# A change to a kernel

A Trainium2 kernel in Tile for eight cores. Each change is traced through the code before it is run; then its result is given, and at the end why.

## The inputs

From the reference program:

~~~python
kernel_name = 'mk_flamingo_gated_d1_seqx_r4_1dc17b'
~~~

The reference program's inputs, by name, type and shape, before any split over the cores:

~~~text
x: bfloat16 [4, 1024, 256]
ctx_1024: bfloat16 [4, 77, 256]
g_xattn: bfloat16 [1]
g_ffn: bfloat16 [1]
L0_xattn_Wq: bfloat16 [256, 256]
L0_xattn_bq: bfloat16 [256]
L0_xattn_Wk: bfloat16 [256, 256]
L0_xattn_bk: bfloat16 [256]
L0_xattn_Wv: bfloat16 [256, 256]
L0_xattn_bv: bfloat16 [256]
L0_xattn_Wo: bfloat16 [256, 256]
L0_xattn_bo: bfloat16 [256]
L0_ffn_w_router: bfloat16 [256, 8]
L0_ffn_w1: bfloat16 [8, 256, 1024]
L0_ffn_b1: bfloat16 [8, 1024]
L0_ffn_w2: bfloat16 [8, 1024, 256]
L0_ffn_b2: bfloat16 [8, 256]
~~~

## The kernel

This version passes the check below.

~~~python
import numpy as np
import ml_dtypes
from concourse import mybir, bass
from concourse.libnrt import PhysicalAddress, get_dma_mask_from_physical, logical_to_physical_core_id
F32 = mybir.dt.float32
BF = mybir.dt.bfloat16
I32 = mybir.dt.int32
U32 = mybir.dt.uint32
AF = mybir.ActivationFunctionType
ALU = mybir.AluOpType
AX = mybir.AxisListType
NG = 2
TT = 2
G = 256
CAP = 256
R = 5
def input_shard_spec():
    return {
        "x": (("core_a", "core_b"), "hbm", None),
        "ctx_1024": (("core_a", "core_b"), None, None),
    }
def _consts():
    ident = np.eye(128, dtype=np.float32)
    iota1 = np.tile(np.arange(1, 257, dtype=np.float32), (128, 1))
    tri = np.triu(np.ones((128, 128), np.float32), 1)
    ones = np.ones((128, 128), np.float32)
    mk = (np.arange(128)[:, None] // 16 == np.arange(8)[None, :]).astype(np.float32)
    r = np.arange(640)
    head = np.where(r < 616, r // 77, -1)
    mv = (head[:, None] == np.arange(128)[None, :] // 16).astype(np.float32)
    md = (head[:, None] == np.arange(8)[None, :]).astype(np.float32)
    mvo = np.concatenate([mv, md], 1).reshape(5, 128, 136).transpose(1, 0, 2).reshape(128, 680)
    i8 = np.tile(np.arange(8, dtype=np.float32), (128, 1))
    rest = np.concatenate([iota1, tri, ones, mvo, i8], 1)
    return np.concatenate([ident, mk], 1).astype(ml_dtypes.bfloat16), rest.astype(ml_dtypes.bfloat16)
def kernel(tc, ins, outs):
    nc = tc.nc
    V = nc.vector
    S = nc.scalar
    T = nc.tensor
    PL = nc.gpsimd
    out = outs[0]
    ET = mybir.EngineType
    id_np, rest_np = _consts()
    id_d = nc.inline_tensor(id_np, "k_ident")
    rest_d = nc.inline_tensor(rest_np, "k_rest")
    CW = rest_np.shape[1]
    with (
        tc.sbuf_pool(name="sb", bufs=1) as sb,
        tc.sbuf_pool(name="rot", bufs=2) as rot,
        tc.sbuf_pool(name="rot3", bufs=4) as rot3,
        tc.psum_pool(name="ps", bufs=1) as ps,
    ):
        banks = [ps.tile([128, 512], F32, name=f"bk{i}") for i in range(8)]
        use = {"list": list(range(8)), "i": 0}
        def phase(lst):
            use["list"], use["i"] = lst, 0
        def view(b, shape, dt):
            n = int(np.prod(shape[1:]))
            ap = banks[b][:] if dt == F32 else banks[b][:].bitcast(dt)
            ap = ap[:, 0:n]
            return ap.rearrange("p (a b) -> p a b", a=shape[1]) if len(shape) == 3 else ap
        def pb(shape, dt):
            b = use["list"][use["i"] % len(use["list"])]
            use["i"] += 1
            return view(b, shape, dt)
        zb = sb.tile([128, 512], BF, name="zb")
        V.memset(zb[:], 0.0)
        for _ in range(8):
            T.matmul(banks[7][:], lhsT=zb[:, 0:128], rhs=zb[:], start=True, stop=True)
        x_sb = sb.tile([128, 4, 256], BF, name="x_sb")
        xv = ins["x"][:, :, :].flatten().rearrange("(p t f) -> p t f", p=128, t=4)
        wnat = {}
        for nm in ("Wk", "Wq", "Wv", "Wo"):
            wnat[nm] = sb.tile([128, 2, 256], BF, name=f"{nm}_nat")
        def ldw(nm, eng):
            eng.dma_start(out=wnat[nm][:], in_=ins[f"L0_xattn_{nm}"][:, :].rearrange("(a p) f -> p a f", p=128))
        brow = sb.tile([8, 128], BF, name="brow")
        brow_src = {}
        def ldb(i, eng):
            nm = ("bq", "bk", "bv", "bo")[i]
            eng.dma_start(out=brow[2 * i : 2 * i + 2, :], in_=ins[f"L0_xattn_{nm}"][:].rearrange("(a p) -> a p", a=2))
        c1_sb = sb.tile([128, 136], BF, name="c1_sb")
        ctx_sb = sb.tile([77, 256], BF, name="ctx_sb")
        c_sb = sb.tile([128, CW], BF, name="c_sb")
        g_b = sb.tile([128, 2], BF, name="g_b")
        bo_b = sb.tile([128, 256], BF, name="bo_b")
        wr = sb.tile([128, 2, 8], BF, name="wr")
        nc.scalar.dma_start(out=c1_sb[:], in_=id_d[:, :])
        nc.sync.dma_start(out=x_sb[:, 0:2, :], in_=xv[:, 0:2, :])
        ldb(1, PL)
        nc.scalar.dma_start(out=ctx_sb[:], in_=ins["ctx_1024"][0, :, :])
        ldw("Wk", nc.sync)
        ldb(0, PL)
        ldw("Wq", nc.scalar)
        ldb(2, PL)
        ldb(3, PL)
        ldw("Wv", nc.sync)
        nc.scalar.dma_start(out=c_sb[:], in_=rest_d[:, :])
        nc.sync.dma_start(out=x_sb[:, 2:4, :], in_=xv[:, 2:4, :])
        PL.dma_start(out=g_b[:, 0:1], in_=ins["g_xattn"][:].partition_broadcast(128))
        PL.dma_start(out=g_b[:, 1:2], in_=ins["g_ffn"][:].partition_broadcast(128))
        ldw("Wo", nc.sync)
        nc.sync.dma_start(out=wr[:], in_=ins["L0_ffn_w_router"][:, :].rearrange("(a p) f -> p a f", p=128))
        nc.sync.dma_start(out=bo_b[:], in_=ins["L0_xattn_bo"][:].partition_broadcast(128))
        ident = c1_sb[:, 0:128]
        mk = c1_sb[:, 128:136]
        kblk = sb.tile([128, 2, 640], BF, name="kblk")
        ctxr = sb.tile([128, 2, 640], BF, name="ctxr")
        b1p = sb.tile([128, 1024], BF, name="b1p")
        b2p = sb.tile([128, 256], BF, name="b2p")
        PL.memset(ctxr[:, :, 616:640], 0.0)
        PL.memset(kblk[:, :, 616:640], 0.0)
        PL.memset(b1p[:], 0.0)
        PL.memset(b2p[:], 0.0)
        nc.sync.dma_start(out=b1p[0:8, :], in_=ins["L0_ffn_b1"][:, :])
        nc.sync.dma_start(out=b2p[0:8, :], in_=ins["L0_ffn_b2"][:, :])
        w1 = []
        w2 = []
        for e in range(8):
            a = sb.tile([128, 2, 1024], BF, name=f"w1_{e}")
            nc.sync.dma_start(out=a[:], in_=ins["L0_ffn_w1"][e, :, :].rearrange("(a p) f -> p a f", p=128))
            b = sb.tile([128, 8, 256], BF, name=f"w2_{e}")
            nc.sync.dma_start(out=b[:], in_=ins["L0_ffn_w2"][e, :, :].rearrange("(a p) f -> p a f", p=128))
            w1.append(a)
            w2.append(b)
        o = 0
        iota1 = c_sb[:, o : o + 256]; o += 256
        tri = c_sb[:, o : o + 128]; o += 128
        ones = c_sb[:, o : o + 128]; o += 128
        mvo = c_sb[:, o : o + 680].rearrange("p (r f) -> p r f", r=5); o += 680
        iota8 = c_sb[:, o : o + 8]; o += 8
        xg = [sb.tile([128, 2, CAP], BF, name=f"xg{i}") for i in range(2)]
        hT = [sb.tile([128, 8, CAP], BF, name=f"hT{i}") for i in range(2)]
        oT = [sb.tile([128, 2, CAP], BF, name=f"oT{i}") for i in range(2)]
        every = sb.tile([128, 8, 1024], BF, name="every")
        def fills():
            for tl in oT:
                PL.memset(tl[:], 0.0)
        wT = {nm: sb.tile([128, 2, 256], BF, name=f"{nm}T") for nm in ("Wk", "Wv", "Wq", "Wo")}
        def wtrans(nm):
            pt = pb([128, 2, 256], BF)
            for k in range(2):
                for a in range(2):
                    T.transpose(pt[:, k, a * 128 : (a + 1) * 128], wnat[nm][:, a, k * 128 : (k + 1) * 128], ident)
            S.copy(wT[nm][:], pt[:])
        x1 = sb.tile([128, 4, 256], F32, name="x1")
        xp = sb.tile([128, 4, 256], F32, name="xp")
        xn2b = sb.tile([128, 4, 256], BF, name="xn2b")
        P = sb.tile([128, 4, 8, CAP], BF, name="P")
        fin = sb.tile([128, 4, 256], BF, name="fin")
        cnt = sb.tile([1, NG, 16], I32, name="cnt")
        st = {}
        gf = sb.tile([128, 2], F32, name="gf")
        tgx = gf[:, 0:1]
        tgf = gf[:, 1:2]
        bf32 = sb.tile([128, 8], F32, name="bf32")
        bcol = sb.tile([128, 8], BF, name="bcol")
        vo = sb.tile([128, 2, R, 136], BF, name="vo")
        def prep_g():
            V.tensor_scalar(gf[:], g_b[:], 40.0, None, ALU.min)
            S.activation(gf[:], gf[:], AF.Exp, scale=2.0)
            V.tensor_scalar(gf[:], gf[:], 1.0, None, ALU.add)
            V.reciprocal(gf[:], gf[:])
            V.tensor_scalar(gf[:], gf[:], -2.0, 1.0, ALU.mult, ALU.add)
        mhalf = sb.tile([128, TT], F32, name="mhalf")
        V.memset(mhalf[:], -0.5)
        def rstd_pool(var, tag):
            y = rot.tile([128, TT], F32, name=f"y{tag}")
            V.tensor_scalar(y[:], var, 1e-5, None, ALU.add)
            PL.tensor_tensor(y[:], y[:], mhalf[:], ALU.pow)
            return y
        def prep_ctx():
            pt = pb([128, 2, 128], BF)
            for k in range(2):
                T.transpose(pt[:, k, 0:77], ctx_sb[:, k * 128 : (k + 1) * 128], ident[0:77, 0:77])
            for k in range(2):
                V.tensor_copy(
                    ctxr[:, k, 0:616].rearrange("p (h t) -> p h t", h=8),
                    pt[:, k, 0:77].unsqueeze(1).to_broadcast([128, 8, 77]),
                )
        def prep_bias():
            pt = pb([128, 8], BF)
            T.transpose(pt[:], brow[:], ident[0:8, 0:8])
            S.copy(bf32[:], pt[:])
            S.copy(bcol[:], pt[:])
        def prep_k():
            kps = pb([128, 2, 128], F32)
            for a in range(2):
                for k in range(2):
                    T.matmul(kps[:, a, 0:77], lhsT=wT["Wk"][:, k, a * 128 : (a + 1) * 128], rhs=ctxr[:, k, 0:77], start=(k == 0), stop=(k == 1))
            for a in range(2):
                V.scalar_tensor_tensor(
                    kblk[:, a, 0:616].rearrange("p (h t) -> p h t", h=8),
                    kps[:, a, 0:77].unsqueeze(1).to_broadcast([128, 8, 77]),
                    bf32[:, 2 + a : 3 + a],
                    mk.unsqueeze(2).to_broadcast([128, 8, 77]),
                    ALU.add, ALU.mult,
                )
        def prep_v(a):
            for r0, rn in ((0, 4), (4, 1)):
                vps = pb([128, 4, 128], F32)
                for r in range(r0, r0 + rn):
                    for k in range(2):
                        T.matmul(vps[:, r - r0, :], lhsT=ctxr[:, k, r * 128 : (r + 1) * 128], rhs=wT["Wv"][:, k, a * 128 : (a + 1) * 128], start=(k == 0), stop=(k == 1))
                V.tensor_tensor(vo[:, a, r0 : r0 + rn, 0:128], vps[:, 0:rn, :], mvo[:, r0 : r0 + rn, 0:128], ALU.mult)
        def prep_c():
            cps = pb([128, 256], F32)
            for k in range(2):
                T.matmul(cps[:], lhsT=bcol[:, 4 + k : 5 + k].to_broadcast([128, 128]), rhs=wT["Wo"][:, k, :], start=(k == 0), stop=(k == 1))
            crow = sb.tile([128, 256], F32, name="crow")
            V.tensor_tensor(crow[:], cps[:], bo_b[:], ALU.add)
            PL.tensor_scalar(crow[:], crow[:], tgx, None, ALU.mult)
            for t in range(4):
                PL.tensor_tensor(xp[:, t, :], crow[:], x_sb[:, t, :], ALU.add)
        worh = sb.tile([128, 2, 8], BF, name="worh")
        worl = sb.tile([128, 2, 8], BF, name="worl")
        swr = sb.tile([128, 8], F32, name="swr")
        cwr = sb.tile([128, 8], F32, name="cwr")
        def prep_r1():
            rps = pb([128, 4, 8], F32)
            for j in range(2):
                for k in range(2):
                    T.matmul(rps[:, j, :], lhsT=wnat["Wo"][:, k, j * 128 : (j + 1) * 128], rhs=wr[:, k, :], start=(k == 0), stop=(k == 1))
            worf = sb.tile([128, 2, 8], F32, name="worf")
            V.tensor_scalar(worf[:], rps[:, 0:2, :], tgx, None, ALU.mult)
            V.tensor_copy(worh[:], worf[:])
            V.tensor_tensor(worl[:], worf[:], worh[:], ALU.subtract)
        def prep_r2():
            rps2 = pb([128, 3, 8], F32)
            for k in range(2):
                T.matmul(rps2[:, 0, :], lhsT=ones, rhs=wr[:, k, :], start=(k == 0), stop=(k == 1))
            for k in range(2):
                T.matmul(rps2[:, 1, :], lhsT=bcol[:, 6 + k : 7 + k].to_broadcast([128, 128]), rhs=wr[:, k, :], start=(k == 0), stop=(k == 1))
            for k in range(2):
                for i, w in enumerate((worh, worl)):
                    T.matmul(rps2[:, 2, :], lhsT=bcol[:, 4 + k : 5 + k].to_broadcast([128, 128]), rhs=w[:, k, :], start=(k == 0 and i == 0), stop=(k == 1 and i == 1))
            cw0 = sb.tile([128, 8], F32, name="cw0")
            V.tensor_copy(swr[:], rps2[:, 0, :])
            V.tensor_copy(cw0[:], rps2[:, 1, :])
            V.scalar_tensor_tensor(cwr[:], cw0[:], tgx, rps2[:, 2, :], ALU.mult, ALU.add)
        def a_ln(g):
            t0 = g * TT
            stt = rot.tile([128, TT, 6], F32, name="st")
            mv = rot.tile([128, TT, 2], F32, name="mv")
            for t in range(TT):
                V.bn_stats(stt[:, t, :], x_sb[:, t0 + t, :])
                V.bn_aggr(mv[:, t, :], stt[:, t, :])
            rs = rstd_pool(mv[:, :, 1], "a")
            xn = rot.tile([128, TT, 256], BF, name="xn")
            for t in range(TT):
                V.tensor_scalar(xn[:, t, :], x_sb[:, t0 + t, :], mv[:, t, 0:1], rs[:, t : t + 1], ALU.subtract, ALU.mult)
            st["xn", g] = xn
        def a_q(g):
            xn = st["xn", g]
            xnT = rot.tile([128, 2, G], BF, name="xnT")
            pt = pb([128, 2, G], BF)
            for k in range(2):
                for t in range(TT):
                    T.transpose(pt[:, k, t * 128 : (t + 1) * 128], xn[:, t, k * 128 : (k + 1) * 128], ident)
            V.tensor_copy(xnT[:], pt[:])
            qT = rot.tile([128, 2, G], BF, name="qT")
            qps = pb([128, 2, G], F32)
            for a in range(2):
                for k in range(2):
                    T.matmul(qps[:, a, :], lhsT=wT["Wq"][:, k, a * 128 : (a + 1) * 128], rhs=xnT[:, k, :], start=(k == 0), stop=(k == 1))
            V.tensor_scalar(qT[:, 0, :], qps[:, 0, :], bf32[:, 0:1], None, ALU.add)
            S.activation(qT[:, 1, :], qps[:, 1, :], AF.Identity, bias=bf32[:, 1:2])
            st["qT", g] = qT
            st["E", g] = rot.tile([128, 10, G], BF, name="E")
        def a_s(g, j):
            qT = st["qT", g]
            E = st["E", g]
            sp = pb([128, 2, G], F32)
            for i in range(2):
                a, r = divmod(2 * j + i, 5)
                T.matmul(sp[:, i, :], lhsT=kblk[:, a, r * 128 : (r + 1) * 128], rhs=qT[:, a, :], start=True, stop=True)
            ab = rot.tile([128, 2, G], F32, name="ab")
            if j in (1, 3):
                S.activation(ab[:], sp[:], AF.Abs)
            else:
                V.tensor_scalar(ab[:].bitcast(I32), sp[:].bitcast(I32), 0x7FFFFFFF, None, ALU.bitwise_and)
            S.activation(E[:, 2 * j : 2 * j + 2, :], ab[:], AF.Exp, scale=0.25)
        def a_xT(g):
            t0 = g * TT
            xT = rot.tile([128, 2, G], BF, name="xT")
            pt = pb([128, 2, G], BF)
            for k in range(2):
                for t in range(TT):
                    T.transpose(pt[:, k, t * 128 : (t + 1) * 128], x_sb[:, t0 + t, k * 128 : (k + 1) * 128], ident)
            S.copy(xT[:], pt[:])
            st["xT", g] = xT
        def a_av(g):
            E = st["E", g]
            at = rot.tile([128, TT, 256], BF, name="at")
            for t in range(TT):
                av = pb([128, 2, 136], F32)
                for a in range(2):
                    for r in range(R):
                        T.matmul(av[:, a, :], lhsT=E[:, a * 5 + r, t * 128 : (t + 1) * 128], rhs=vo[:, a, r, :], start=(r == 0), stop=(r == 4))
                rd = rot.tile([128, 2, 8], F32, name="rd")
                V.reciprocal(rd[:], av[:, :, 128:136])
                V.tensor_tensor(
                    at[:, t, :].rearrange("p (a h d) -> p a h d", a=2, h=8),
                    av[:, :, 0:128].rearrange("p a (h d) -> p a h d", h=8),
                    rd[:].unsqueeze(3).to_broadcast([128, 2, 8, 16]),
                    ALU.mult,
                )
            st["at", g] = at
        def a_o(g):
            t0 = g * TT
            at = st["at", g]
            xT = st["xT", g]
            atT = rot.tile([128, 2, G], BF, name="atT")
            pt = pb([128, 2, G], BF)
            for k in range(2):
                for t in range(TT):
                    T.transpose(pt[:, k, t * 128 : (t + 1) * 128], at[:, t, k * 128 : (k + 1) * 128], ident)
            V.tensor_copy(atT[:], pt[:])
            op = pb([128, TT, 256], F32)
            for t in range(TT):
                for k in range(2):
                    T.matmul(op[:, t, :], lhsT=atT[:, k, t * 128 : (t + 1) * 128], rhs=wT["Wo"][:, k, :], start=(k == 0), stop=(k == 1))
            lp = pb([128, TT, 8], F32)
            for t in range(TT):
                ts = slice(t * 128, (t + 1) * 128)
                mm = [(xT, wr), (atT, worh), (atT, worl)]
                for i, (l_, r_) in enumerate(mm):
                    for k in range(2):
                        T.matmul(lp[:, t, :], lhsT=l_[:, k, ts], rhs=r_[:, k, :], start=(i == 0 and k == 0), stop=(i == 2 and k == 1))
            V.scalar_tensor_tensor(x1[:, t0 : t0 + TT, :], op[:], tgx, xp[:, t0 : t0 + TT, :], ALU.mult, ALU.add)
            u = rot.tile([128, TT, 8], F32, name="u")
            V.tensor_tensor(u[:], lp[:], cwr[:].unsqueeze(1).to_broadcast([128, TT, 8]), ALU.add)
            st["u", g] = u
        def a_ln2(g):
            t0 = g * TT
            st2 = rot.tile([128, TT, 6], F32, name="st2")
            mv2 = rot.tile([128, TT, 2], F32, name="mv2")
            for t in range(TT):
                V.bn_stats(st2[:, t, :], x1[:, t0 + t, :])
                V.bn_aggr(mv2[:, t, :], st2[:, t, :])
            rs2 = rstd_pool(mv2[:, :, 1], "b")
            nm2 = rot.tile([128, TT], F32, name="nm2")
            V.tensor_scalar(nm2[:], mv2[:, :, 0], -1.0, None, ALU.mult)
            st["rs2", g] = rs2
            st["nm2", g] = nm2
            st["mv2", g] = mv2
        def a_router1(g):
            t0 = g * TT
            u, nm2, rs2, mv2 = (st[k, g] for k in ("u", "nm2", "rs2", "mv2"))
            m8 = rot.tile([128, TT, 8], F32, name="m8")
            i8 = rot.tile([128, TT, 8], U32, name="i8")
            d = rot.tile([128, TT, 8], F32, name="d")
            for t in range(TT):
                V.scalar_tensor_tensor(u[:, t, :], swr[:], nm2[:, t : t + 1], u[:, t, :], ALU.mult, ALU.add)
                V.max(m8[:, t, :], u[:, t, :])
                V.max_index(i8[:, t, :], m8[:, t, :], u[:, t, :])
                V.tensor_scalar(d[:, t, :], u[:, t, :], m8[:, t, 0:1], rs2[:, t : t + 1], ALU.subtract, ALU.mult)
            ea = rot.tile([128, TT, 8], F32, name="ea")
            th = rot.tile([128, TT, 8], F32, name="th")
            S.activation(th[:], d[:], AF.Tanh, scale=0.5)
            ix = rot.tile([128, TT, 2], F32, name="ix")
            V.tensor_copy(ix[:], i8[:, :, 0:2])
            mask = rot.tile([128, TT, 8], BF, name="mask")
            m2 = rot.tile([128, TT, 8], BF, name="m2")
            for t in range(TT):
                V.tensor_scalar(m2[:, t, :], iota8, ix[:, t, 1:2], None, ALU.is_equal)
                V.scalar_tensor_tensor(mask[:, t, :], iota8, ix[:, t, 0:1], m2[:, t, :], ALU.is_equal, ALU.add)
            pp = pb([128, TT + 1, 8], F32)
            T.matmul(pp[:, 0, :], lhsT=tri, rhs=mask[:, 0, :], start=True, stop=True)
            T.matmul(pp[:, 1, :], lhsT=ones, rhs=mask[:, 0, :], start=True, stop=False)
            T.matmul(pp[:, 1, :], lhsT=tri, rhs=mask[:, 1, :], start=False, stop=True)
            T.matmul(pp[:, 2, :], lhsT=ones, rhs=mask[:, 0, :], start=True, stop=False)
            T.matmul(pp[:, 2, :], lhsT=ones, rhs=mask[:, 1, :], start=False, stop=True)
            V.tensor_scalar(xn2b[:, t0, :], x1[:, t0, :], mv2[:, 0, 0:1], rs2[:, 0:1], ALU.subtract, ALU.mult)
            V.tensor_scalar(xn2b[:, t0 + 1, :], x1[:, t0 + 1, :], mv2[:, 1, 0:1], rs2[:, 1:2], ALU.subtract, ALU.mult)
            pos = rot.tile([128, TT, 8], F32, name="pos")
            V.scalar_tensor_tensor(pos[:], pp[:, 0:TT, :], 1.0, mask[:], ALU.add, ALU.mult)
            V.tensor_scalar(cnt[0:1, g, 0:8], pp[0:1, TT, :], 1.0, None, ALU.max)
            V.tensor_scalar(cnt[0:1, g, 8:16], pp[0:1, TT, :], 128.0, None, ALU.max)
            st["pos", g] = pos
            eb = rot.tile([128, TT, 8], F32, name="eb")
            V.tensor_scalar(eb[:], th[:], -1.0, 1.0, ALU.mult, ALU.add)
            V.reciprocal(eb[:], eb[:])
            V.scalar_tensor_tensor(ea[:], th[:], 1.0, eb[:], ALU.add, ALU.mult)
            sm = rot.tile([128, TT], F32, name="sm")
            V.tensor_reduce(sm[:], ea[:], AX.X, ALU.add)
            V.reciprocal(sm[:], sm[:])
            V.tensor_scalar(sm[:], sm[:], tgf, None, ALU.mult)
            gate = rot.tile([128, TT, 8], BF, name="gate")
            for t in range(TT):
                V.scalar_tensor_tensor(gate[:, t, :], ea[:, t, :], sm[:, t : t + 1], mask[:, t, :], ALU.mult, ALU.mult)
            st["gate", g] = gate
        vsr = [V.shape_register(e) for e in range(16)]
        def shapes_v(g):
            why = "counts are clamped to >= 128 and sum a 0/1 mask over 256 tokens"
            _, vs = nc.values_load_multi_w_load_instructions(cnt[0:1, g, 8:16], engines=(ET.DVE,), min_val=128, max_val=CAP, skip_runtime_bounds_check_because=why)
            for q in range(2):
                V.move_shape(vsr[8 * g + 4 * q : 8 * g + 4 * q + 4], [[(1, vs[4 * q + i]), (1, 1), (1, 1), (1, 1)] for i in range(4)])
        def a_P(g, e):
            t0 = g * TT
            vr = vsr[8 * g + e]
            for t in range(TT):
                if 8 * g + e < 3:
                    V.tensor_scalar(P[:, t0 + t, e, :], iota1, st["pos", g][:, t, e : e + 1], None, ALU.is_equal)
                    continue
                V.tensor_scalar(P[:, t0 + t, e, :].shape_from_register(vr), iota1.shape_from_register(vr), st["pos", g][:, t, e : e + 1], None, ALU.is_equal)
        xps = view(5, [128, 2, CAP], F32)
        ops = view(6, [128, 2, CAP], F32)
        yps = view(7, [128, TT, 256], F32)
        hb = {"i": 0}
        psr = [T.shape_register(e) for e in range(16)]
        zsr = [T.shape_register(16 + e) for e in range(16)]
        asr = [S.shape_register(e) for e in range(16)]
        def shapes(g):
            why = "counts are clamped to >= 1 and sum a 0/1 mask over 256 tokens"
            _, vs = nc.values_load_multi_w_load_instructions(cnt[0:1, g, 0:8], engines=(ET.PE, ET.Activation), min_val=1, max_val=CAP, skip_runtime_bounds_check_because=why)
            for q in range(2):
                T.move_shape(psr[8 * g + 4 * q : 8 * g + 4 * q + 4], [[(1, vs[4 * q + i]), (1, 1), (1, 1), (1, 1)] for i in range(4)])
                T.move_shape(zsr[8 * g + 4 * q : 8 * g + 4 * q + 4], [[(0, vs[4 * q + i]), (1, 1), (1, 1), (1, 1)] for i in range(4)])
                S.move_shape(asr[8 * g + 4 * q : 8 * g + 4 * q + 4], [[(1, vs[4 * q + i]), (CAP, 2), (1, 1), (1, 1)] for i in range(4)])
        def m_gather(i):
            g, e = divmod(i, 8)
            t0 = g * TT
            pr, ar = psr[i], asr[i]
            for k in range(2):
                for t in range(TT):
                    T.matmul(xps[:, k, :].shape_from_register(pr), lhsT=xn2b[:, t0 + t, k * 128 : (k + 1) * 128], rhs=P[:, t0 + t, e, :].shape_from_register(pr), start=(t == 0), stop=(t == TT - 1))
            S.activation(xg[i % 2][:].shape_from_register(ar), xps[:].shape_from_register(ar), AF.Identity)
        def m_w1(i):
            g, e = divmod(i, 8)
            b = i % 2
            pr, ar = psr[i], asr[i]
            for m2_ in range(4):
                hl = (3, 4) if i < 4 else (3, 4, 0)
                hp = view(hl[hb["i"] % len(hl)], [128, 2, CAP], F32)
                hb["i"] += 1
                for mi in range(2):
                    m = m2_ * 2 + mi
                    T.matmul(hp[:, mi, :].shape_from_register(pr), lhsT=b1p[:, m * 128 : (m + 1) * 128], rhs=ident[:, e : e + 1].to_broadcast([128, CAP]).shape_from_register(zsr[i]), start=True, stop=False)
                    for k in range(2):
                        T.matmul(hp[:, mi, :].shape_from_register(pr), lhsT=w1[e][:, k, m * 128 : (m + 1) * 128], rhs=xg[b][:, k, :].shape_from_register(pr), start=False, stop=(k == 1))
                S.activation(hT[b][:, 2 * m2_ : 2 * m2_ + 2, :].shape_from_register(ar), hp[:].shape_from_register(ar), AF.Gelu_apprx_tanh)
        def m_w2(i):
            g, e = divmod(i, 8)
            b = i % 2
            pr, ar = psr[i], asr[i]
            for f in range(2):
                T.matmul(ops[:, f, :].shape_from_register(pr), lhsT=b2p[:, f * 128 : (f + 1) * 128], rhs=ident[:, e : e + 1].to_broadcast([128, CAP]).shape_from_register(zsr[i]), start=True, stop=False)
                for m in range(8):
                    T.matmul(ops[:, f, :].shape_from_register(pr), lhsT=w2[e][:, m, f * 128 : (f + 1) * 128], rhs=hT[b][:, m, :].shape_from_register(pr), start=False, stop=(m == 7))
            S.activation(oT[b][:].shape_from_register(ar), ops[:].shape_from_register(ar), AF.Identity)
        def m_S(i):
            g, e = divmod(i, 8)
            t0 = g * TT
            sps = view(2, [128, 512], F32)
            sv = sps[:, 0:128].bitcast(BF)
            for t in range(TT):
                T.transpose(sv[:, t * 128 : (t + 1) * 128], P[:, t0 + t, e, 0:128], ident)
            for t in range(TT):
                T.matmul(sps[:, 128:129], lhsT=P[:, t0 + t, e, 0:128], rhs=st["gate", g][:, t, e : e + 1], start=(t == 0), stop=(t == TT - 1))
            Sm = rot3.tile([128, 256], BF, name="Sm")
            gs = rot3.tile([128, 1], F32, name="gs")
            V.tensor_copy(Sm[:], sv)
            V.tensor_copy(gs[:], sps[:, 128:129])
            st["S", i] = Sm
            st["gs", i] = gs
        def m_oT(i):
            ots = (view(2, [128, 512], F32)[:, 256:384] if i < 3 else view(1, [128, 512], F32)[:, 0:128]).bitcast(BF)
            for f in range(2):
                T.transpose(ots[:, f * 128 : (f + 1) * 128], oT[i % 2][:, f, 0:128], ident)
            O = rot.tile([128, 256], BF, name="O")
            V.tensor_scalar(O[:], ots[:], st["gs", i][:], None, ALU.mult)
            st["O", i] = O
        def m_scatter(i):
            e = i % 8
            if e == 0:
                T.matmul(yps[:].rearrange("p a b -> p (a b)"), lhsT=ident, rhs=zb[:], start=True, stop=False, skip_group_check=True)
            for t in range(TT):
                T.matmul(yps[:, t, :], lhsT=st["S", i][:, t * 128 : (t + 1) * 128], rhs=st["O", i][:], start=False, stop=(e == 7), skip_group_check=True)
        def m_fin(g):
            t0 = g * TT
            V.tensor_tensor(fin[:, t0 : t0 + TT, :], yps[:], x1[:, t0 : t0 + TT, :], ALU.add)
        prep_ctx()
        a_ln(0)
        prep_bias()
        wtrans("Wk")
        wtrans("Wq")
        prep_k()
        a_q(0)
        for j in range(5):
            a_s(0, j)
        prep_g()
        wtrans("Wv")
        for a in range(2):
            PL.tensor_copy(vo[:, a, :, 128:136], mvo[:, :, 128:136])
        prep_v(0)
        prep_v(1)
        wtrans("Wo")
        a_xT(0)
        prep_c()
        prep_r1()
        prep_r2()
        a_av(0)
        a_ln(1)
        fills()
        phase([0, 1])
        a_q(1)
        for j in range(5):
            a_s(1, j)
        gl = sb.tile([128, 1], BF, name="gl")
        S.activation(gl[:], st["E", 1][:, 9, 0:1], AF.Gelu_apprx_tanh)
        phase([3, 4, 5, 6, 7])
        a_o(0)
        a_ln2(0)
        a_router1(0)
        phase([0, 1])
        PL.memset(every[:, :, :], 0.0)
        for e in range(3):
            a_P(0, e)
        shapes_v(0)
        a_xT(1)
        a_av(1)
        a_o(1)
        a_ln2(1)
        a_router1(1)
        ov = out[:, :, :].flatten().rearrange("(r p f) -> p r f", r=8, p=128)
        recvs = []
        with tc.collective(replica_groups=[list(range(8))], shared_outs=[every[:]], sems=2) as cc:
            def send(g):
                cols = slice(g * 512, g * 512 + 512)
                for arm in tc.SwitchCoreId([ET.Pool], n=256):
                    rank = arm.logical % 8
                    root = logical_to_physical_core_id(arm.logical - rank, arm.node_id_4 & 1, trn_type="TRN2")
                    pa = PhysicalAddress.from_phys(root)
                    if rank == 0:
                        cc.wait_entry_barrier(synchronizes=[every[:, :, cols]])
                        cc.wait_inc(cc.sems[g], sum(recv_counts(arm)), acquire=[every[:, :, cols]])
                    else:
                        cc.remote_dma(
                            every[:, rank, cols], fin[:, 2 * g : 2 * g + 2, :].rearrange("p t f -> p (t f)"),
                            remote_sem=cc.sems[g], pid=pa.pnc, routing_id=pa.rid,
                            dma_engine_mask=get_dma_mask_from_physical(arm.pa.phys, root),
                        )
            def recv_counts(arm):
                base = arm.logical - arm.logical % 8
                ph = [logical_to_physical_core_id(base + r, arm.node_id_4 & 1, trn_type="TRN2") for r in range(8)]
                return [bin(get_dma_mask_from_physical(p, ph[0])).count("1") for p in ph[1:]]
            def store(g):
                cols = slice(g * 512, g * 512 + 512)
                nc.sync.dma_start(out=ov[:, 1:8, cols], in_=every[:, 1:8, cols])
                nc.sync.dma_start(out=ov[:, 0, cols], in_=fin[:, 2 * g : 2 * g + 2, :].rearrange("p t f -> p (t f)"))
            N = 8 * NG
            ms = tc.manual_schedule(engines={ET.PE, ET.Activation, ET.DVE})
            ms.__enter__()
            shapes(0)
            m_gather(0)
            for i in range(N + 2):
                if i < N:
                    m_w1(i)
                    if i + 3 < N:
                        if i + 3 == 8:
                            shapes_v(1)
                        a_P((i + 3) // 8, (i + 3) % 8)
                    m_S(i)
                if i + 1 < N:
                    if (i + 1) % 8 == 0:
                        shapes((i + 1) // 8)
                    m_gather(i + 1)
                if i > 1:
                    m_oT(i - 2)
                if 0 < i <= N:
                    m_w2(i - 1)
                if i > 1:
                    m_scatter(i - 2)
                    if (i - 2) % 8 == 7:
                        m_fin((i - 2) // 8)
                        send((i - 2) // 8)
            ms.__exit__(None, None, None)
            for g in range(NG):
                store(g)
~~~

## The check

Each version is built for the chip and then run in the instruction-level simulator with its race detector on. The run must end, and the outputs must be finite and agree with the reference within bounds. A version can fail by a data race, a semaphore race, a deadlock, NaN or inf, wrong values, a read of memory that it has not written, or a refusal by the build. The simulator fills memory that was never written with NaN and refuses most reads of bytes that still belong to an earlier tile. Tile gives a tile its slot at its first write; tiles of one tag take their slots in the order in which the code first writes them, while other ready work may be reordered; a deadlock over slots is found when the kernel is built. The race detector takes semaphore waits and drains, with what follows from them, as order. Queue order serves between TensorE's matmuls and transposes, except in the row-tile case below; on another engine it does not order a compute instruction's write after an earlier compute instruction's read, whatever the distance. It also counts as data races, when nothing orders them, two engines on one PSUM bank and 32-partition quadrant, reads included; two matmuls from different row tiles of one tiling mode into one bank and quadrant; and two Pool instructions in which different Q7 cores both read or both write the same 16 partitions, the cores being counted from each operand's start partition. A wait on an engine's compute instruction covers its earlier compute instructions. Most reads of SBUF or PSUM bytes last written under another tensor's name are refused, padding included.

## Change 1, to the kernel above

~~~diff
--- before.py
+++ after.py
@@ -50,6 +50,7 @@
         tc.sbuf_pool(name="rot", bufs=2) as rot,
         tc.sbuf_pool(name="rot3", bufs=4) as rot3,
         tc.psum_pool(name="ps", bufs=1) as ps,
+        tc.manual_schedule(engines={ET.PE, ET.Activation, ET.DVE}),
     ):
         banks = [ps.tile([128, 512], F32, name=f"bk{i}") for i in range(8)]
         use = {"list": list(range(8)), "i": 0}
@@ -66,6 +67,8 @@
             return view(b, shape, dt)
         zb = sb.tile([128, 512], BF, name="zb")
         V.memset(zb[:], 0.0)
+        mhalf = sb.tile([128, TT], F32, name="mhalf")
+        V.memset(mhalf[:], -0.5)
         for _ in range(8):
             T.matmul(banks[7][:], lhsT=zb[:, 0:128], rhs=zb[:], start=True, stop=True)
         x_sb = sb.tile([128, 4, 256], BF, name="x_sb")
@@ -157,14 +160,13 @@
         bf32 = sb.tile([128, 8], F32, name="bf32")
         bcol = sb.tile([128, 8], BF, name="bcol")
         vo = sb.tile([128, 2, R, 136], BF, name="vo")
-        def prep_g():
+        def prep_g1():
             V.tensor_scalar(gf[:], g_b[:], 40.0, None, ALU.min)
             S.activation(gf[:], gf[:], AF.Exp, scale=2.0)
+        def prep_g2():
             V.tensor_scalar(gf[:], gf[:], 1.0, None, ALU.add)
             V.reciprocal(gf[:], gf[:])
             V.tensor_scalar(gf[:], gf[:], -2.0, 1.0, ALU.mult, ALU.add)
-        mhalf = sb.tile([128, TT], F32, name="mhalf")
-        V.memset(mhalf[:], -0.5)
         def rstd_pool(var, tag):
             y = rot.tile([128, TT], F32, name=f"y{tag}")
             V.tensor_scalar(y[:], var, 1e-5, None, ALU.add)
@@ -189,21 +191,25 @@
             for a in range(2):
                 for k in range(2):
                     T.matmul(kps[:, a, 0:77], lhsT=wT["Wk"][:, k, a * 128 : (a + 1) * 128], rhs=ctxr[:, k, 0:77], start=(k == 0), stop=(k == 1))
-            for a in range(2):
-                V.scalar_tensor_tensor(
-                    kblk[:, a, 0:616].rearrange("p (h t) -> p h t", h=8),
-                    kps[:, a, 0:77].unsqueeze(1).to_broadcast([128, 8, 77]),
-                    bf32[:, 2 + a : 3 + a],
-                    mk.unsqueeze(2).to_broadcast([128, 8, 77]),
-                    ALU.add, ALU.mult,
-                )
-        def prep_v(a):
-            for r0, rn in ((0, 4), (4, 1)):
+            st["kps"] = kps
+        def prep_kb(a):
+            V.scalar_tensor_tensor(
+                kblk[:, a, 0:616].rearrange("p (h t) -> p h t", h=8),
+                st["kps"][:, a, 0:77].unsqueeze(1).to_broadcast([128, 8, 77]),
+                bf32[:, 2 + a : 3 + a],
+                mk.unsqueeze(2).to_broadcast([128, 8, 77]),
+                ALU.add, ALU.mult,
+            )
+        def prep_v_mm(a):
+            for p, (r0, rn) in enumerate(((0, 4), (4, 1))):
                 vps = pb([128, 4, 128], F32)
                 for r in range(r0, r0 + rn):
                     for k in range(2):
                         T.matmul(vps[:, r - r0, :], lhsT=ctxr[:, k, r * 128 : (r + 1) * 128], rhs=wT["Wv"][:, k, a * 128 : (a + 1) * 128], start=(k == 0), stop=(k == 1))
-                V.tensor_tensor(vo[:, a, r0 : r0 + rn, 0:128], vps[:, 0:rn, :], mvo[:, r0 : r0 + rn, 0:128], ALU.mult)
+                st["vps", a, p] = vps
+        def prep_v_ev(a):
+            for p, (r0, rn) in enumerate(((0, 4), (4, 1))):
+                V.tensor_tensor(vo[:, a, r0 : r0 + rn, 0:128], st["vps", a, p][:, 0:rn, :], mvo[:, r0 : r0 + rn, 0:128], ALU.mult)
         def prep_c():
             cps = pb([128, 256], F32)
             for k in range(2):
@@ -245,42 +251,57 @@
             mv = rot.tile([128, TT, 2], F32, name="mv")
             for t in range(TT):
                 V.bn_stats(stt[:, t, :], x_sb[:, t0 + t, :])
+            for t in range(TT):
                 V.bn_aggr(mv[:, t, :], stt[:, t, :])
-            rs = rstd_pool(mv[:, :, 1], "a")
+            st["mv", g] = mv
+            st["rs", g] = rstd_pool(mv[:, :, 1], "a")
+        def a_xn(g):
+            t0 = g * TT
+            mv, rs = st["mv", g], st["rs", g]
             xn = rot.tile([128, TT, 256], BF, name="xn")
             for t in range(TT):
                 V.tensor_scalar(xn[:, t, :], x_sb[:, t0 + t, :], mv[:, t, 0:1], rs[:, t : t + 1], ALU.subtract, ALU.mult)
             st["xn", g] = xn
-        def a_q(g):
+        def a_xnT(g):
             xn = st["xn", g]
             xnT = rot.tile([128, 2, G], BF, name="xnT")
             pt = pb([128, 2, G], BF)
-            for k in range(2):
-                for t in range(TT):
+            for t in range(TT):
+                for k in range(2):
                     T.transpose(pt[:, k, t * 128 : (t + 1) * 128], xn[:, t, k * 128 : (k + 1) * 128], ident)
-            V.tensor_copy(xnT[:], pt[:])
-            qT = rot.tile([128, 2, G], BF, name="qT")
+            (V.tensor_copy if g == 0 else S.copy)(xnT[:], pt[:])
+            st["xnT", g] = xnT
+        def a_q(g):
+            xnT = st["xnT", g]
             qps = pb([128, 2, G], F32)
             for a in range(2):
                 for k in range(2):
                     T.matmul(qps[:, a, :], lhsT=wT["Wq"][:, k, a * 128 : (a + 1) * 128], rhs=xnT[:, k, :], start=(k == 0), stop=(k == 1))
-            V.tensor_scalar(qT[:, 0, :], qps[:, 0, :], bf32[:, 0:1], None, ALU.add)
-            S.activation(qT[:, 1, :], qps[:, 1, :], AF.Identity, bias=bf32[:, 1:2])
-            st["qT", g] = qT
+            st["qps", g] = qps
+            st["qT", g] = rot.tile([128, 2, G], BF, name="qT")
             st["E", g] = rot.tile([128, 10, G], BF, name="E")
+        def a_qe(g, a, eng):
+            if eng is V:
+                V.tensor_scalar(st["qT", g][:, a, :], st["qps", g][:, a, :], bf32[:, a : a + 1], None, ALU.add)
+            else:
+                S.activation(st["qT", g][:, a, :], st["qps", g][:, a, :], AF.Identity, bias=bf32[:, a : a + 1])
         def a_s(g, j):
             qT = st["qT", g]
-            E = st["E", g]
             sp = pb([128, 2, G], F32)
             for i in range(2):
                 a, r = divmod(2 * j + i, 5)
                 T.matmul(sp[:, i, :], lhsT=kblk[:, a, r * 128 : (r + 1) * 128], rhs=qT[:, a, :], start=True, stop=True)
-            ab = rot.tile([128, 2, G], F32, name="ab")
-            if j in (1, 3):
+            st["sp", g, j] = sp
+        def a_abs(g, j, eng):
+            ab = rot3.tile([128, 2, G], F32, name="ab")
+            sp = st["sp", g, j]
+            if eng is S:
                 S.activation(ab[:], sp[:], AF.Abs)
             else:
                 V.tensor_scalar(ab[:].bitcast(I32), sp[:].bitcast(I32), 0x7FFFFFFF, None, ALU.bitwise_and)
-            S.activation(E[:, 2 * j : 2 * j + 2, :], ab[:], AF.Exp, scale=0.25)
+            st["ab", g, j] = ab
+        def a_exp(g, j):
+            S.activation(st["E", g][:, 2 * j : 2 * j + 2, :], st["ab", g, j][:], AF.Exp, scale=0.25)
         def a_xT(g):
             t0 = g * TT
             xT = rot.tile([128, 2, G], BF, name="xT")
@@ -290,37 +311,41 @@
                     T.transpose(pt[:, k, t * 128 : (t + 1) * 128], x_sb[:, t0 + t, k * 128 : (k + 1) * 128], ident)
             S.copy(xT[:], pt[:])
             st["xT", g] = xT
-        def a_av(g):
+        def a_av(g, t):
             E = st["E", g]
-            at = rot.tile([128, TT, 256], BF, name="at")
-            for t in range(TT):
-                av = pb([128, 2, 136], F32)
-                for a in range(2):
-                    for r in range(R):
-                        T.matmul(av[:, a, :], lhsT=E[:, a * 5 + r, t * 128 : (t + 1) * 128], rhs=vo[:, a, r, :], start=(r == 0), stop=(r == 4))
-                rd = rot.tile([128, 2, 8], F32, name="rd")
-                V.reciprocal(rd[:], av[:, :, 128:136])
-                V.tensor_tensor(
-                    at[:, t, :].rearrange("p (a h d) -> p a h d", a=2, h=8),
-                    av[:, :, 0:128].rearrange("p a (h d) -> p a h d", h=8),
-                    rd[:].unsqueeze(3).to_broadcast([128, 2, 8, 16]),
-                    ALU.mult,
-                )
-            st["at", g] = at
-        def a_o(g):
-            t0 = g * TT
+            av = pb([128, 2, 136], F32)
+            for a in range(2):
+                for r in range(R):
+                    T.matmul(av[:, a, :], lhsT=E[:, a * 5 + r, t * 128 : (t + 1) * 128], rhs=vo[:, a, r, :], start=(r == 0), stop=(r == 4))
+            st["av", g, t] = av
+            if t == 0:
+                st["at", g] = rot.tile([128, TT, 256], BF, name="at")
+        def a_norm(g, t):
+            av = st["av", g, t]
+            rd = rot.tile([128, 2, 8], F32, name="rd")
+            V.reciprocal(rd[:], av[:, :, 128:136])
+            V.tensor_tensor(
+                st["at", g][:, t, :].rearrange("p (a h d) -> p a h d", a=2, h=8),
+                av[:, :, 0:128].rearrange("p a (h d) -> p a h d", h=8),
+                rd[:].unsqueeze(3).to_broadcast([128, 2, 8, 16]),
+                ALU.mult,
+            )
+        def a_atT(g, eng):
             at = st["at", g]
-            xT = st["xT", g]
             atT = rot.tile([128, 2, G], BF, name="atT")
             pt = pb([128, 2, G], BF)
-            for k in range(2):
-                for t in range(TT):
+            for t in range(TT):
+                for k in range(2):
                     T.transpose(pt[:, k, t * 128 : (t + 1) * 128], at[:, t, k * 128 : (k + 1) * 128], ident)
-            V.tensor_copy(atT[:], pt[:])
+            (V.tensor_copy if eng is V else S.copy)(atT[:], pt[:])
+            st["atT", g] = atT
+        def a_o(g):
+            xT, atT = st["xT", g], st["atT", g]
             op = pb([128, TT, 256], F32)
             for t in range(TT):
                 for k in range(2):
                     T.matmul(op[:, t, :], lhsT=atT[:, k, t * 128 : (t + 1) * 128], rhs=wT["Wo"][:, k, :], start=(k == 0), stop=(k == 1))
+            st["op", g] = op
             lp = pb([128, TT, 8], F32)
             for t in range(TT):
                 ts = slice(t * 128, (t + 1) * 128)
@@ -328,9 +353,13 @@
                 for i, (l_, r_) in enumerate(mm):
                     for k in range(2):
                         T.matmul(lp[:, t, :], lhsT=l_[:, k, ts], rhs=r_[:, k, :], start=(i == 0 and k == 0), stop=(i == 2 and k == 1))
-            V.scalar_tensor_tensor(x1[:, t0 : t0 + TT, :], op[:], tgx, xp[:, t0 : t0 + TT, :], ALU.mult, ALU.add)
+            st["lp", g] = lp
+        def a_x1(g):
+            t0 = g * TT
+            V.scalar_tensor_tensor(x1[:, t0 : t0 + TT, :], st["op", g][:], tgx, xp[:, t0 : t0 + TT, :], ALU.mult, ALU.add)
+        def a_u(g):
             u = rot.tile([128, TT, 8], F32, name="u")
-            V.tensor_tensor(u[:], lp[:], cwr[:].unsqueeze(1).to_broadcast([128, TT, 8]), ALU.add)
+            V.tensor_tensor(u[:], st["lp", g][:], cwr[:].unsqueeze(1).to_broadcast([128, TT, 8]), ALU.add)
             st["u", g] = u
         def a_ln2(g):
             t0 = g * TT
@@ -338,47 +367,63 @@
             mv2 = rot.tile([128, TT, 2], F32, name="mv2")
             for t in range(TT):
                 V.bn_stats(st2[:, t, :], x1[:, t0 + t, :])
+            for t in range(TT):
                 V.bn_aggr(mv2[:, t, :], st2[:, t, :])
-            rs2 = rstd_pool(mv2[:, :, 1], "b")
+            st["mv2", g] = mv2
+            st["rs2", g] = rstd_pool(mv2[:, :, 1], "b")
             nm2 = rot.tile([128, TT], F32, name="nm2")
             V.tensor_scalar(nm2[:], mv2[:, :, 0], -1.0, None, ALU.mult)
-            st["rs2", g] = rs2
             st["nm2", g] = nm2
-            st["mv2", g] = mv2
-        def a_router1(g):
-            t0 = g * TT
-            u, nm2, rs2, mv2 = (st[k, g] for k in ("u", "nm2", "rs2", "mv2"))
+        def a_top2(g):
+            u, nm2 = st["u", g], st["nm2", g]
             m8 = rot.tile([128, TT, 8], F32, name="m8")
             i8 = rot.tile([128, TT, 8], U32, name="i8")
+            for t in range(TT):
+                V.scalar_tensor_tensor(u[:, t, :], swr[:], nm2[:, t : t + 1], u[:, t, :], ALU.mult, ALU.add)
+            for t in range(TT):
+                V.max(m8[:, t, :], u[:, t, :])
+            for t in range(TT):
+                V.max_index(i8[:, t, :], m8[:, t, :], u[:, t, :])
+            mask = rot.tile([128, TT, 8], BF, name="mask")
+            m1 = rot.tile([128, TT, 8], BF, name="m1")
+            m2 = rot.tile([128, TT, 8], BF, name="m2")
+            io = iota8.unsqueeze(1).to_broadcast([128, TT, 8])
+            V.tensor_tensor(m1[:], io, i8[:, :, 0:1].to_broadcast([128, TT, 8]), ALU.is_equal)
+            V.tensor_tensor(m2[:], io, i8[:, :, 1:2].to_broadcast([128, TT, 8]), ALU.is_equal)
+            V.tensor_tensor(mask[:], m1[:], m2[:], ALU.add)
+            st["m8", g] = m8
+            st["mask", g] = mask
+        def a_pos_mm(g):
+            mask = st["mask", g]
+            pp = pb([128, TT + 1, 8], F32)
+            T.matmul(pp[:, 2, :], lhsT=ones, rhs=mask[:, 0, :], start=True, stop=False)
+            T.matmul(pp[:, 2, :], lhsT=ones, rhs=mask[:, 1, :], start=False, stop=True)
+            T.matmul(pp[:, 1, :], lhsT=ones, rhs=mask[:, 0, :], start=True, stop=False)
+            T.matmul(pp[:, 1, :], lhsT=tri, rhs=mask[:, 1, :], start=False, stop=True)
+            T.matmul(pp[:, 0, :], lhsT=tri, rhs=mask[:, 0, :], start=True, stop=True)
+            st["pp", g] = pp
+        def a_xn2(g):
+            t0 = g * TT
+            mv2, rs2 = st["mv2", g], st["rs2", g]
+            for t in range(TT):
+                V.tensor_scalar(xn2b[:, t0 + t, :], x1[:, t0 + t, :], mv2[:, t, 0:1], rs2[:, t : t + 1], ALU.subtract, ALU.mult)
+        def a_pos(g):
+            pp = st["pp", g]
+            V.tensor_scalar(cnt[0:1, g, 0:8], pp[0:1, TT, :], 1.0, None, ALU.max)
+            V.tensor_scalar(cnt[0:1, g, 8:16], pp[0:1, TT, :], 128.0, None, ALU.max)
+            pos = rot.tile([128, TT, 8], F32, name="pos")
+            V.scalar_tensor_tensor(pos[:], pp[:, 0:TT, :], 1.0, st["mask", g][:], ALU.add, ALU.mult)
+            st["pos", g] = pos
+        def a_d(g):
             d = rot.tile([128, TT, 8], F32, name="d")
             for t in range(TT):
-                V.scalar_tensor_tensor(u[:, t, :], swr[:], nm2[:, t : t + 1], u[:, t, :], ALU.mult, ALU.add)
-                V.max(m8[:, t, :], u[:, t, :])
-                V.max_index(i8[:, t, :], m8[:, t, :], u[:, t, :])
-                V.tensor_scalar(d[:, t, :], u[:, t, :], m8[:, t, 0:1], rs2[:, t : t + 1], ALU.subtract, ALU.mult)
-            ea = rot.tile([128, TT, 8], F32, name="ea")
+                V.tensor_scalar(d[:, t, :], st["u", g][:, t, :], st["m8", g][:, t, 0:1], st["rs2", g][:, t : t + 1], ALU.subtract, ALU.mult)
             th = rot.tile([128, TT, 8], F32, name="th")
             S.activation(th[:], d[:], AF.Tanh, scale=0.5)
-            ix = rot.tile([128, TT, 2], F32, name="ix")
-            V.tensor_copy(ix[:], i8[:, :, 0:2])
-            mask = rot.tile([128, TT, 8], BF, name="mask")
-            m2 = rot.tile([128, TT, 8], BF, name="m2")
-            for t in range(TT):
-                V.tensor_scalar(m2[:, t, :], iota8, ix[:, t, 1:2], None, ALU.is_equal)
-                V.scalar_tensor_tensor(mask[:, t, :], iota8, ix[:, t, 0:1], m2[:, t, :], ALU.is_equal, ALU.add)
-            pp = pb([128, TT + 1, 8], F32)
-            T.matmul(pp[:, 0, :], lhsT=tri, rhs=mask[:, 0, :], start=True, stop=True)
-            T.matmul(pp[:, 1, :], lhsT=ones, rhs=mask[:, 0, :], start=True, stop=False)
-            T.matmul(pp[:, 1, :], lhsT=tri, rhs=mask[:, 1, :], start=False, stop=True)
-            T.matmul(pp[:, 2, :], lhsT=ones, rhs=mask[:, 0, :], start=True, stop=False)
-            T.matmul(pp[:, 2, :], lhsT=ones, rhs=mask[:, 1, :], start=False, stop=True)
-            V.tensor_scalar(xn2b[:, t0, :], x1[:, t0, :], mv2[:, 0, 0:1], rs2[:, 0:1], ALU.subtract, ALU.mult)
-            V.tensor_scalar(xn2b[:, t0 + 1, :], x1[:, t0 + 1, :], mv2[:, 1, 0:1], rs2[:, 1:2], ALU.subtract, ALU.mult)
-            pos = rot.tile([128, TT, 8], F32, name="pos")
-            V.scalar_tensor_tensor(pos[:], pp[:, 0:TT, :], 1.0, mask[:], ALU.add, ALU.mult)
-            V.tensor_scalar(cnt[0:1, g, 0:8], pp[0:1, TT, :], 1.0, None, ALU.max)
-            V.tensor_scalar(cnt[0:1, g, 8:16], pp[0:1, TT, :], 128.0, None, ALU.max)
-            st["pos", g] = pos
+            st["th", g] = th
+        def a_gate(g):
+            th = st["th", g]
+            ea = rot.tile([128, TT, 8], F32, name="ea")
             eb = rot.tile([128, TT, 8], F32, name="eb")
             V.tensor_scalar(eb[:], th[:], -1.0, 1.0, ALU.mult, ALU.add)
             V.reciprocal(eb[:], eb[:])
@@ -389,7 +434,7 @@
             V.tensor_scalar(sm[:], sm[:], tgf, None, ALU.mult)
             gate = rot.tile([128, TT, 8], BF, name="gate")
             for t in range(TT):
-                V.scalar_tensor_tensor(gate[:, t, :], ea[:, t, :], sm[:, t : t + 1], mask[:, t, :], ALU.mult, ALU.mult)
+                V.scalar_tensor_tensor(gate[:, t, :], ea[:, t, :], sm[:, t : t + 1], st["mask", g][:, t, :], ALU.mult, ALU.mult)
             st["gate", g] = gate
         vsr = [V.shape_register(e) for e in range(16)]
         def shapes_v(g):
@@ -481,49 +526,99 @@
         def m_fin(g):
             t0 = g * TT
             V.tensor_tensor(fin[:, t0 : t0 + TT, :], yps[:], x1[:, t0 : t0 + TT, :], ALU.add)
+        a_ln(0)
         prep_ctx()
-        a_ln(0)
         prep_bias()
         wtrans("Wk")
         wtrans("Wq")
+        prep_g1()
+        a_xn(0)
         prep_k()
+        prep_kb(0)
+        a_xnT(0)
+        a_ln(1)
         a_q(0)
-        for j in range(5):
-            a_s(0, j)
-        prep_g()
+        a_qe(0, 0, V)
+        a_qe(0, 1, S)
+        prep_kb(1)
+        a_s(0, 0)
+        a_s(0, 1)
         wtrans("Wv")
+        a_abs(0, 0, S)
+        a_exp(0, 0)
+        a_abs(0, 1, V)
+        a_s(0, 2)
+        a_s(0, 3)
+        a_exp(0, 1)
+        a_abs(0, 2, V)
+        a_s(0, 4)
+        prep_v_mm(0)
         for a in range(2):
             PL.tensor_copy(vo[:, a, :, 128:136], mvo[:, :, 128:136])
-        prep_v(0)
-        prep_v(1)
+        a_abs(0, 3, V)
+        a_exp(0, 2)
+        prep_v_ev(0)
+        a_xn(1)
+        a_exp(0, 3)
+        a_abs(0, 4, S)
+        prep_v_mm(1)
+        prep_v_ev(1)
+        a_exp(0, 4)
+        a_xnT(1)
         wtrans("Wo")
-        a_xT(0)
+        a_q(1)
+        a_av(0, 0)
+        prep_g2()
+        a_norm(0, 0)
+        a_av(0, 1)
+        a_qe(1, 1, S)
+        a_norm(0, 1)
+        a_qe(1, 0, V)
         prep_c()
         prep_r1()
+        a_xT(0)
+        phase([0, 1])
+        a_s(1, 0)
+        a_abs(1, 0, S)
+        a_s(1, 1)
+        phase([3, 4, 5, 6, 7])
+        a_atT(0, V)
+        a_exp(1, 0)
         prep_r2()
-        a_av(0)
-        a_ln(1)
-        fills()
+        a_o(0)
+        a_abs(1, 1, S)
+        a_x1(0)
+        a_u(0)
+        a_exp(1, 1)
         phase([0, 1])
-        a_q(1)
-        for j in range(5):
-            a_s(1, j)
+        a_s(1, 2)
+        a_ln2(0)
+        a_abs(1, 2, S)
+        a_s(1, 3)
+        a_exp(1, 2)
+        a_top2(0)
+        phase([3, 4, 5, 6, 7])
+        a_pos_mm(0)
+        a_abs(1, 3, V)
+        a_xn2(0)
+        a_exp(1, 3)
+        phase([0, 1])
+        a_s(1, 4)
+        a_pos(0)
+        a_P(0, 0)
+        a_d(0)
+        a_abs(1, 4, S)
+        a_exp(1, 4)
+        a_P(0, 1)
+        a_gate(0)
         gl = sb.tile([128, 1], BF, name="gl")
         S.activation(gl[:], st["E", 1][:, 9, 0:1], AF.Gelu_apprx_tanh)
-        phase([3, 4, 5, 6, 7])
-        a_o(0)
-        a_ln2(0)
-        a_router1(0)
-        phase([0, 1])
-        PL.memset(every[:, :, :], 0.0)
-        for e in range(3):
-            a_P(0, e)
+        a_xT(1)
+        a_P(0, 2)
         shapes_v(0)
-        a_xT(1)
-        a_av(1)
-        a_o(1)
-        a_ln2(1)
-        a_router1(1)
+        fills()
+        for r in range(8):
+            PL.memset(every[:, r, :], 0.0)
         ov = out[:, :, :].flatten().rearrange("(r p f) -> p r f", r=8, p=128)
         recvs = []
         with tc.collective(replica_groups=[list(range(8))], shared_outs=[every[:]], sems=2) as cc:
@@ -551,8 +646,6 @@
                 nc.sync.dma_start(out=ov[:, 1:8, cols], in_=every[:, 1:8, cols])
                 nc.sync.dma_start(out=ov[:, 0, cols], in_=fin[:, 2 * g : 2 * g + 2, :].rearrange("p t f -> p (t f)"))
             N = 8 * NG
-            ms = tc.manual_schedule(engines={ET.PE, ET.Activation, ET.DVE})
-            ms.__enter__()
             shapes(0)
             m_gather(0)
             for i in range(N + 2):
@@ -563,6 +656,25 @@
                             shapes_v(1)
                         a_P((i + 3) // 8, (i + 3) % 8)
                     m_S(i)
+                    if i == 0:
+                        a_av(1, 0)
+                        a_av(1, 1)
+                        a_norm(1, 0)
+                        a_norm(1, 1)
+                    if i == 1:
+                        a_atT(1, V)
+                        a_o(1)
+                        a_x1(1)
+                        a_u(1)
+                        a_ln2(1)
+                    if i == 2:
+                        a_top2(1)
+                        a_pos_mm(1)
+                        a_xn2(1)
+                        a_pos(1)
+                        a_d(1)
+                    if i == 3:
+                        a_gate(1)
                 if i + 1 < N:
                     if (i + 1) % 8 == 0:
                         shapes((i + 1) // 8)
@@ -576,6 +688,5 @@
                     if (i - 2) % 8 == 7:
                         m_fin((i - 2) // 8)
                         send((i - 2) // 8)
-            ms.__exit__(None, None, None)
             for g in range(NG):
                 store(g)
~~~

### Trace

1. The diff, in order.
 - `tc.manual_schedule(engines={ET.PE, ET.Activation, ET.DVE})` moves from the loop to the outer `with`. Those three engines now follow code order throughout.
 - `mhalf` is created earlier.
 - `prep_g` splits into `prep_g1`/`prep_g2` (`gf`), `prep_k` into `prep_k`/`prep_kb`, `prep_v` into `prep_v_mm`/`prep_v_ev`.
 - `a_ln`, `a_q`, `a_s`, `a_av`, `a_o` and `a_router1` split, with PSUM views kept in `st`. `ab` moves from `rot` (2 slots) to `rot3` (4).
 - `ix` goes and `m1` comes. `mask` now comes from three `tensor_tensor`.
 - The straight-line part is reordered with more `phase` calls. `fills()` and the `every` memset move later, the memset as eight.
 - Group 1's attention tail and router move into loop trips 0 to 3, inside the collective.

2. Is a PSUM bank reused before its view is read? `pb` over banks 0..7 runs: ctx 0, bias 1, Wk 2, Wq 3, kps 4, xnT(0) 5, qps(0) 6, sp(0,0) 7, sp(0,1) 0, Wv 1, sp(0,2) 2, sp(0,3) 3, sp(0,4) 4, vps(0) 5 and 6, vps(1) 7 and 0, xnT(1) 1, Wo 2, qps(1) 3, av(0,0) 4, av(0,1) 5, cps 6, rps 7, xT(0) 0. Bank 4 is the tight one: `prep_kb(1)` reads kps before `a_s(0, 4)` writes. Bank 6: both `a_qe(0, ...)` precede `prep_v_mm(0)`. Banks 7 and 0: both `a_abs` stand before `prep_v_mm(1)`. Bank 3: `a_abs(0, 3, V)` precedes `a_q(1)`. Bank 4 again: `a_abs(0, 4, S)` precedes `a_av(0, 0)`. Each reader is ahead of the overwrite.

3. The phase switches. [0,1]: sp(1,0) takes 0 and sp(1,1) takes 1; `a_abs(1, 0, S)` is between. [3..7]: atT 3, rps2 4, op 5, lp 6; qps(1) in bank 3 was read by both `a_qe(1, ...)`. [0,1] restarts: sp(1,2) in 0, sp(1,3) in 1, and `a_abs(1, 1, S)` has read bank 1 already. [3..7]: pp(0) in bank 3, after the `atT` copy. [0,1]: sp(1,4) in 0, after `a_abs(1, 2, S)`; `a_xT(1)` takes 1, after `a_abs(1, 3, V)`. No live view is lost.

4. Loop trips. Trip 0: `m_w1(0)` uses banks 3 and 4; pp(0) in bank 3 was read by `a_pos(0)`. `a_av(1, 0)` takes 0 and `a_av(1, 1)` takes 1, then both norms. Trip 1: atT 0, op 1, lp 0 after the atT copy; `a_x1` and `a_u` read them. Trip 2: pp(1) in 1, after `a_x1(1)`; `a_pos(1)` reads it. Trip 4 is the first where `m_w1` adds bank 0, and trip 5 the first where `m_oT(3)` uses bank 1. `m_gather`, `m_w2` and `m_scatter` keep 5, 6 and 7, whose earlier views (op, lp, rps) were read before the loop.

5. Does the new matmul order in `a_pos_mm` break accumulation? pp[2] opens and closes, then pp[1], then pp[0]. The Trainium skill's PSUM page says a `first_mm` clears bits over the bank but not data, so closed groups keep their sums.

6. Two engines on one bank: `a_qe(0, 0, V)` and `a_qe(0, 1, S)` read bank 6 together in principle. Both are views of one tile `bk6`, and Tile serializes same-bank pairs of two engines within a tensor. The old `a_q` relied on the same tracking across V and S, which the manual schedule does not remove: semaphores are a later stage than ordering.

7. Can slots deadlock under fixed order? `ab`: order abs00, exp00, abs01, exp01, abs02, abs03, exp02, exp03, abs04, exp04, and similar for group 1. At most two are live, with four slots. For each tag with two tiles per run (`xn`, `E`, `u`, `mask`, `pos`, `gate`, `ya`, `yb`, ...) no reuse occurs in two slots. `rd` has four tiles, each consumed in its own `a_norm`. `Sm`/`gs`: m_S(4) needs the slot of 0, whose scatter is in trip 2. Nothing waits on a later line.

8. Pool is outside the manual set, and `a_ln2(1)` puts a Pool `pow` in trip 1, before `send(0)` in trip 9. Could rank 0's `wait_inc` in `send(0)` block that `pow`? The switch on Pool holds an arm that reads `fin`, written by `m_fin(0)`. DVE order puts `m_fin(0)` after `a_xn2(1)`, which reads `rs2`, the `pow` output. The dependency therefore holds `pow` ahead of the switch, and no cycle forms.

9. Who writes before each moved read? `tgx`: `prep_g2` comes before `prep_c` and `prep_r1`; nobody reads `gf` between g1 and g2. `vo`: both `prep_v_ev` and the Pool copies precede `a_av(0, 0)`. `kblk` half 1: `a_s(0, 2)` is the first to need a=1, and `prep_kb(1)` is earlier. `cwr`: `prep_r2` before `a_u(0)`. `E` of group 1: `a_exp(1, 4)` before `gl` and trip 0. `gate` 0: before `m_S(0)`. Group 1: `pos` and `cnt` in trip 2, `pos` used by `a_P(1, 0)` in trip 5, `cnt` by `shapes_v(1)` in trip 5 and `shapes(1)` in trip 7; `gate` in trip 3, used at trip 8; `xn2b` in trip 2, used by `m_gather(8)` in trip 7.

10. Is `V.tensor_tensor(m1[:], io, i8[:, :, 0:1].to_broadcast(...), ALU.is_equal)` legal, bf16 against uint32? The skill's VectorE page says compute is fp32 and integer operands are converted, exact below 2^24; indices are 0..7. Both inputs are SBUF at partition 0, so the quadrant hazard is absent. The mask stays 0/1, since the two indices differ.

11. `fills()` zeroes `oT` before `m_w2(0)` in code order; the whole tile is still cleared ahead of `m_oT`. The eight memsets cover all of `every` before the collective opens. Space: `ab` adds 4 KiB; the tiles total roughly 180 KiB, well under 208 KiB.

12. Weighing. Bank rotation, slots, order and operands all close. The riskiest new access is the Pool `pow` inside the collective, closed by `fin` being read in the switch. How the builder treats a collective opened inside a manual schedule is not printed. The forecast is a pass.

Verdict before the run: it passes the check (chance of passing: 80 in 100).

### Result

The version passed the check.

## Why change 1 passed

A near version read memory that it had not written, or went out of bounds:

~~~text
concourse.bass_interp.WorkerFailure: Worker process crashed during simulation: 1 (exit code 1), 2 (exit code 1), 3 (exit code 1), 4 (exit code 1), 5 (exit code 1), 6 (exit code 1), 7 (exit code 1), 8 (exit code 1)
Worker 1 raised RuntimeError: Attempt to read data for sbuf tensor vo_219 (id: 60) accessed memory that's partially uninitialized
(The other workers' errors are in this exception's `raised`, and on stderr.)
~~~

From that version to this one:

~~~diff
--- before.py
+++ after.py
@@ -554,4 +554,6 @@
         a_s(0, 4)
         prep_v_mm(0)
+        for a in range(2):
+            PL.tensor_copy(vo[:, a, :, 128:136], mvo[:, :, 128:136])
         a_abs(0, 3, V)
         a_exp(0, 2)
@@ -615,6 +617,4 @@
         a_P(0, 2)
         shapes_v(0)
-        for a in range(2):
-            PL.tensor_copy(vo[:, a, :, 128:136], mvo[:, :, 128:136])
         fills()
         for r in range(8):
~~~

The place most easily broken is the softmax denominator. `a_av` reads the whole row `rhs=vo[:, a, r, :]`, 136 columns, but `prep_v_ev` writes only `0:128`. Columns `128:136` come solely from the Pool line `PL.tensor_copy(vo[:, a, :, 128:136], mvo[:, :, 128:136])`. Tile derives read-after-write dependencies from the accesses traced so far, so that copy has to stand before the first reader in the code. In the passing version it follows `prep_v_mm(0)`, ahead of `a_av(0, 0)`, and the matmul is made to wait for it although Pool is a different engine.

The near version put the same loop after `shapes_v(0)`, behind `a_av(0, 0)` and `a_av(0, 1)`. Those reads then had no earlier writer of the eight columns to wait for, and the later copy instead had to wait for them. The simulator's "partially uninitialized" on `vo_219` fits: 128 of 136 columns written. The message names the tensor, not the reader; likely the reader is the first matmul of `a_av(0, 0)`. The deciding rule, that a reader waits only for writers traced before it, comes from Tile's tracking of access history and the order of the code; the message confirms the missing write. In the kernel before the change the copy stood before `prep_v(0)`, ahead of `a_av(0)`.

On a chip. No chip run of this version is shown, and a pass in the simulator leaves that open.

The trace in hindsight. The forecast was right. Step 9 decided it: "both `prep_v_ev` and the Pool copies precede `a_av(0, 0)`", which is exactly the order that the near version broke. It took one line and did not say that the copy alone covers columns 128 to 135. The bank sequence, slot order and the +4 KiB for `ab` recount correctly, and the space total near 180 KiB holds. Step 8's worry about `wait_inc` also falls away because by default it executes nothing and holds no engine. Step 12 left open how the builder treats a collective inside a manual schedule; the pass settles that for this kernel.

To carry over. When a phase is split and interleaved, list for each matmul operand every writer of every column it reads, small side-columns filled by another engine included, and check that each stands in the code before the first reader.
